# A change to a kernel

A Trainium2 kernel in Tile for eight cores. Each change is traced through the code before it is run; then its result is given, and at the end why.

## The inputs

From the reference program:

~~~python
kernel_name = 'mk_seq_postln_d1_jaxref_r4_98ecc4'
~~~

The reference program's inputs, by name, type and shape, before any split over the cores:

~~~text
L0_attn_hidden: bfloat16 [8, 512, 512]
L0_attn_time_decay: bfloat16 [512]
L0_attn_time_first: bfloat16 [512]
L0_attn_time_mix_key: bfloat16 [1, 1, 512]
L0_attn_time_mix_value: bfloat16 [1, 1, 512]
L0_attn_time_mix_receptance: bfloat16 [1, 1, 512]
L0_attn_Wk: bfloat16 [512, 512]
L0_attn_Wv: bfloat16 [512, 512]
L0_attn_Wr: bfloat16 [512, 512]
L0_attn_Wo: bfloat16 [512, 512]
L0_ffn_router_w: bfloat16 [8, 512]
L0_ffn_down_w: bfloat16 [8, 16, 512]
L0_ffn_up_w: bfloat16 [8, 512, 16]
~~~

## The kernel

This version passes the check below. Parts that the changes do not touch are left out, as marked.

~~~python
import heapq
import random
from concourse import mybir, bass
from concourse.libnrt import PhysicalAddress, get_dma_mask_from_physical, logical_to_physical_core_id
from concourse.masks import make_identity
A = mybir.AluOpType
AF = mybir.ActivationFunctionType
F32 = mybir.dt.float32
BF = mybir.dt.bfloat16
ET = mybir.EngineType
T = 512
H = 512
NC = 4
TC = 128
NT = T // TC
NEG = -1.0e38
RHO_MAX = 22.0
R_MAX = 20.0
S_MAX = 40.0
EPS = 1e-5
BANKS = 7
ROUNDS = 600
FILL = [13.6 + 0.3 * n for n in range(8)] + [46.0 + 0.8 * n for n in range(18)]
def input_shard_spec():
    return {"L0_attn_hidden": (("core_a", "core_b", "hbm"), None, None)}
class Op:
    __slots__ = ("engs", "reads", "writes", "fn", "preds", "succs", "prio", "n", "bank", "boost")
class Plan:
    LAT = 0.15
    PENALTY = {"V": 0.6}
    def __init__(self, arrivals):
        self.ops = []
        self.arrivals = arrivals
        self.group = ""
    def op(self, engs, reads, writes, fn, bank=None):
        o = Op()
        o.engs, o.reads, o.writes, o.fn, o.bank, o.boost = engs, list(reads), list(writes), fn, bank, self.group
        o.n = len(self.ops)
        self.ops.append(o)
    def link(self):
        ops = self.ops
        self.users = users = {}
        last_w, readers = {}, {}
        for o in ops:
            o.preds, o.succs = set(), set()
            for r in o.reads:
# ... lines 47 to 49 left out
            for w in o.writes:
                if w in last_w:
                    o.preds.add(last_w[w])
                for p in readers.get(w, []):
                    if p is not o:
                        o.preds.add(p)
                last_w[w] = o
                readers[w] = []
# ... lines 58 to 60 left out
            for p in o.preds:
                p.succs.add(o)
        for o in reversed(ops):
            o.prio = min(o.engs.values()) + max([s.prio + self.LAT for s in o.succs], default=0.0)
    def order(self, key):
        ops, users = self.ops, self.users
        free, busy = BANKS, {}
        left = {}
        for o in ops:
            if o.bank:
                left[o.bank] = len(users[o.bank])
        done, start = {}, {}
        npred = {o.n: len(o.preds) for o in ops}
        ready_at = {}
        for o in ops:
            if not o.preds:
                ready_at[o.n] = max([self.arrivals.get(r, 0.0) for r in o.reads], default=0.0)
        eng_free = {}
        pend = set(ready_at)
        events = [0.0]
        released = []
        seq = []
        t = 0.0
        while pend or len(seq) < len(ops):
# ... lines 85 to 93 left out
            while again:
                again = False
                cand = sorted((n for n in pend if ready_at[n] <= t + 1e-9), key=lambda n: (-key[n], n))
                for n in cand:
                    o = ops[n]
                    if o.bank and o.bank not in busy and free <= 0:
                        continue
                    best = min(o.engs, key=lambda e: max(eng_free.get(e, 0.0), t) + o.engs[e] + self.PENALTY.get(e, 0.0))
                    if eng_free.get(best, 0.0) > t + 1e-9:
                        continue
                    c = o.engs[best]
                    if o.bank and o.bank not in busy:
                        busy[o.bank] = True
                        free -= 1
                    eng_free[best] = t + c
                    seq.append((t, n, best))
                    pend.discard(n)
                    heapq.heappush(events, t + c)
# ... lines 112 to 117 left out
                    for s in sorted(o.succs, key=lambda q: q.n):
                        npred[s.n] -= 1
                        ready_at[s.n] = max(ready_at.get(s.n, 0.0), t + c + self.LAT)
                        if npred[s.n] == 0:
                            a = max([self.arrivals.get(r, 0.0) for r in s.reads], default=0.0)
                            ready_at[s.n] = max(ready_at[s.n], a)
                            pend.add(s.n)
                            heapq.heappush(events, ready_at[s.n])
                    again = True
                    break
            for n in pend:
                if ready_at[n] > t:
                    heapq.heappush(events, ready_at[n])
        return t, seq
    def search(self, rounds):
        self.link()
        rng = random.Random(1)
        names = sorted({o.boost for o in self.ops})
        best = None
        cur = {g: 0.0 for g in names}
        noise = [0.0] * len(self.ops)
        for i in range(rounds):
            trial, tn = dict(cur), list(noise)
            if i:
                if rng.random() < 0.5:
                    g = rng.choice(names)
                    trial[g] += rng.gauss(0, 3.0)
                else:
                    for _ in range(rng.randint(1, 8)):
                        tn[rng.randrange(len(tn))] += rng.gauss(0, 3.0)
            end, seq = self.order([o.prio + trial[o.boost] + tn[o.n] for o in self.ops])
            if best is None or end <= best[0]:
                best = (end, seq)
                cur, noise = trial, tn
        return best
    def issue(self):
        for t, n, e in self.search(ROUNDS)[1]:
            if self.ops[n].fn is not None:
                self.ops[n].fn(e)
def kernel(tc, ins, outs):
    nc = tc.nc
    V, S, P, PE, SP = nc.vector, nc.scalar, nc.gpsimd, nc.tensor, nc.sync
    out = outs[0]
    x_d = ins["L0_attn_hidden"]
    S.preload_act_table_set("natural_log_exp_and_others")
    with (
        tc.sbuf_pool(name="const", bufs=1) as cp,
        tc.psum_pool(name="ps", bufs=1) as pp,
        nc.allow_low_precision(reason="bf16 intermediates"),
    ):
        sb = {}
        def st(name, shape, dt=BF):
            sb[name] = cp.tile(shape, dt, name=name)
            return sb[name]
        x = st("x", [128, NT, H])
        w = {nm: st(nm, [128, NC, H]) for nm in ("Wk", "Wv", "Wr", "Wo")}
        vec, vec2 = st("vec", [12, 128]), st("vec2", [8, 128])
        dwn, rwn, upn = st("dwn", [128, H]), st("rwn", [8, H]), st("upn", [128, NC, 8, 16])
        def rows(nm):
            ap = ins["L0_attn_" + nm]
            ap = ap[0, 0, :] if len(ap.shape) == 3 else ap[:]
            return ap.rearrange("(c p) -> c p", p=128)
        def loadw(nm, lo=0, hi=H):
            SP.dma_start(out=w[nm][:, :, lo:hi], in_=ins["L0_attn_" + nm].rearrange("(c p) f -> p c f", p=128)[:, :, lo:hi])
        SP.dma_start(out=x[:, 0, :], in_=x_d[0, 0:128, :])
        S.dma_start(out=vec[0:4, :], in_=rows("time_mix_key"))
        SP.dma_start(out=x[:, 1, :], in_=x_d[0, 128:256, :])
        loadw("Wk", 0, 256)
        S.dma_start(out=vec[4:8, :], in_=rows("time_mix_value"))
        S.dma_start(out=vec[8:12, :], in_=rows("time_mix_receptance"))
        S.dma_start(out=vec2[4:8, :], in_=rows("time_first"))
        SP.dma_start(out=vec2[0:4, :], in_=rows("time_decay"))
        loadw("Wk", 256, 512)
        loadw("Wv")
        loadw("Wr")
        for j in range(2, NT):
            SP.dma_start(out=x[:, j, :], in_=x_d[0, 128 * j:128 * j + 128, :])
        loadw("Wo")
        SP.dma_start(out=dwn[:], in_=ins["L0_ffn_down_w"].rearrange("e i h -> (e i) h"))
        SP.dma_start(out=rwn[:], in_=ins["L0_ffn_router_w"][:, :])
        for e in range(8):
            SP.dma_start(out=upn[:, :, e, :], in_=ins["L0_ffn_up_w"][e].rearrange("(c p) i -> p c i", p=128))
        arrivals = {"x0": 12.5, "x1": 12.6, "Wk0": 13.5, "Wk1": 14.3, "vec": 13.5, "vec2": 14.2, "Wv": 16.0, "Wr": 17.6, "x2": 18.0, "x3": 18.4,
                    "Wo": 20.0, "dwn": 20.5, "upn": 23.0}
        pl = Plan(arrivals)
        op = pl.op
        ident = st("ident", [128, 128])
        make_identity(nc, ident[:])
        zero = st("zero", [128, 512])
        V.memset(zero[:], 0.0)
        c20 = st("c20", [128, 1], F32)
        V.memset(c20[:], R_MAX)
        c22 = st("c22", [128, 1], F32)
        V.memset(c22[:], RHO_MAX)
        ceps = st("ceps", [128, 1], F32)
        V.memset(ceps[:], EPS)
        tdl = st("tdl", [128, 128])
        V.memset(tdl[:], 0.0)
        ones = st("ones", [128, 128])
        V.memset(ones[:], 1.0 / H)
        HT = st("HT", [128, NC, T + 1])
        HD, HK, HV, HR, Y = (st(nm, [128, NC, T]) for nm in ("HD", "HK", "HV", "HR", "Y"))
        MX, NU, DE = (st(nm, [128, NC, T + 1]) for nm in ("MX", "NU", "DE"))
# ... lines 221 to 225 left out
        P.tensor_scalar(out=nident[:], in0=ident[:], scalar1=-1.0, scalar2=0.0, op0=A.mult, op1=A.add)
        sel = st("sel", [128, NC, 256])
        P.tensor_tensor(out=sel[:], in0=ident[:, 0:4].unsqueeze(2).to_broadcast([128, NC, 256]),
                        in1=ident[:, 32:36].unsqueeze(2).to_broadcast([128, NC, 256]), op=A.add)
        EV = {"V": V, "P": P}
        bank = {}
        def ps(key, shape, dt):
            if key not in bank:
                bank[key] = pp.tile(shape, dt, name=key, tag="b", bufs=BANKS)
            return bank[key]
        def evac(e, out, in_, scale=1.0):
            if e == "S":
                S.activation(out=out, in_=in_, func=AF.Copy, scale=scale)
            elif scale == 1.0:
                V.tensor_copy(out=out, in_=in_)
            else:
                V.tensor_scalar(out=out, in0=in_, scalar1=scale, scalar2=None, op0=A.mult)
        pw = pp.tile([128, 512], F32, name="pw", tag="w", bufs=1)
        for n in range(8):
            PE.matmul(pw[:], lhsT=zero[:, 0:128], rhs=zero[:], start=True, stop=True)
        cv = st("cv", [128, 12], F32)
        td, tfc, tde, tp = st("td", [128, NC], F32), st("tfc", [128, NC], F32), st("tde", [4, 128], F32), st("tp", [128, NC], F32)
        op({"PE": 0.12}, ["vec"], ["pv"], lambda e: PE.transpose(ps("pv", [128, 12], BF)[:], vec[:], ident[0:12, 0:12]), bank="pv")
        op({"V": 0.08}, ["pv"], ["cv"], lambda e: V.tensor_copy(out=cv[:], in_=bank["pv"][:]))
        op({"PE": 0.12}, ["vec2"], ["pv2"], lambda e: PE.transpose(ps("pv2", [128, 8], BF)[:], vec2[:], ident[0:8, 0:8]), bank="pv2")
        op({"S": 0.06}, ["pv2"], ["tp"], lambda e: S.activation(out=tp[:], in_=bank["pv2"][:, 0:4], func=AF.Exp))
        op({"V": 0.07}, ["pv2"], ["tfc"], lambda e: V.tensor_copy(out=tfc[:], in_=bank["pv2"][:, 4:8]))
        op({"V": 0.07}, ["tp"], ["td"], lambda e: V.tensor_scalar(out=td[:], in0=tp[:], scalar1=-1.0, scalar2=None, op0=A.mult))
        op({"S": 0.2}, ["vec2"], ["tde"], lambda e: S.activation(out=tde[:], in_=vec2[0:4, :], func=AF.Exp))
        op({"V": 0.135}, ["tde"], ["tdl0"], lambda e: V.tensor_scalar(out=tdl[0:4, :], in0=tde[:], scalar1=-1.0, scalar2=None, op0=A.mult))
        op({"V": 0.2}, ["tde", "tdl0"], ["tdl"], lambda e: V.scalar_tensor_tensor(out=tdl[32:36, :], in0=tde[:], scalar=-1.0, in1=tdl[0:4, :], op0=A.mult, op1=A.subtract))
        def trans(j):
            def mm(e):
                t = ps(f"ph{j}", [128, NC, TC], BF)
                for c in range(NC):
                    PE.transpose(t[:, c, :], x[:, j, 128 * c:128 * c + 128], ident[:])
            op({"PE": 0.27}, [f"x{j}"], [f"ph{j}"], mm, bank=f"ph{j}")
            op({"S": 0.48, "V": 0.335}, [f"ph{j}"], [f"HT{j}"],
               lambda e: evac(e, HT[:, :, TC * j + 1:TC * j + 1 + TC], bank[f"ph{j}"][:]))
        def hts(t0, tn):
            return [f"HT{j}" for j in range(max(0, (t0 - 1) // TC), (t0 + tn - 1) // TC + 1)]
        def diff(t0, tn, eng):
            op({eng: tn * 4 * (0.00215 if eng == "P" else 0.0006)}, hts(t0, tn), [f"HD{t0}"],
               lambda e: EV[eng].tensor_tensor(out=HD[:, :, t0:t0 + tn], in0=HT[:, :, t0 + 1:t0 + 1 + tn], in1=HT[:, :, t0:t0 + tn], op=A.subtract))
        def mix(n, M, t0, tn, eng):
            for i in range(NC):
                def f(e, i=i):
                    o, d, m = M[:, i, t0:t0 + tn], HD[:, i, t0:t0 + tn], cv[:, 4 * n + i:4 * n + i + 1]
                    if e == "S":
                        S.activation(out=o, in_=d, func=AF.Copy, scale=m)
                    else:
                        EV[e].tensor_scalar(out=o, in0=d, scalar1=m, scalar2=1.0, op0=A.mult, op1=A.mult)
                op({"P": 0.23 + tn * 0.00085, "V": 0.14 if tn == 128 else 0.2, "S": 0.14 + tn * 0.00105}, [f"HD{t0}", "cv"], [f"M{n}{i}@{t0}"], f)
            op({"P": tn * 4 * 0.00215, "V": tn * 4 * 0.0006}, [f"M{n}{i}@{t0}" for i in range(NC)] + hts(t0, tn), [f"M{n}@{t0}"],
               lambda e: EV[e].tensor_tensor(out=M[:, :, t0:t0 + tn], in0=M[:, :, t0:t0 + tn], in1=HT[:, :, t0:t0 + tn], op=A.add))
        wak = st("wak", [128, NC, H])
        def prescale_k(h):
            for c in range(NC):
                def f(e, c=c):
                    o, i, m = wak[:, c, 256 * h:256 * h + 256], w["Wk"][:, c, 256 * h:256 * h + 256], cv[:, c:c + 1]
                    if e == "S":
                        S.activation(out=o, in_=i, func=AF.Copy, scale=m)
                    else:
                        EV[e].tensor_scalar(out=o, in0=i, scalar1=m, scalar2=1.0, op0=A.mult, op1=A.mult)
                op({"V": 0.2, "S": 0.4, "P": 0.45}, [f"Wk{h}", "cv"], [f"wak{h}{c}"], f)
        DR, UP, dr, dm = st("DR", [128, NC, 137]), st("UP", [128, H]), st("dr", [128, NC, 136]), st("dm", [128, 136])
        V.memset(DR[:, :, 136:137], -1.0 / H)
        def ffn_weights():
            pl.group = "ffn"
            def mm(e):
                pd = ps("pd", [128, NC, 136], BF)
                for c in range(NC):
                    PE.transpose(pd[:, c, 0:128], dwn[:, 128 * c:128 * c + 128], ident[:])
                    PE.transpose(pd[:, c, 128:136], rwn[:, 128 * c:128 * c + 128], ident[0:8, 0:8])
            op({"PE": 0.5}, ["dwn"], ["pd"], mm, bank="pd")
            def ev(e):
                evac(e, dr[:, :, 0:128], bank["pd"][:, :, 0:128], -1.0)
                evac(e, dr[:, :, 128:136], bank["pd"][:, :, 128:136])
            op({"S": 0.56, "V": 0.42}, ["pd"], ["dr"], ev)
            def mm2(e):
                pm = ps("pm", [128, 136], F32)
                for c in range(NC):
                    PE.matmul(pm[:], lhsT=ones[:], rhs=dr[:, c, :], start=(c == 0), stop=(c == NC - 1))
            op({"PE": 0.3}, ["dr"], ["pm"], mm2, bank="pm")
            op({"S": 0.2, "V": 0.2}, ["pm"], ["dm"], lambda e: evac(e, dm[:], bank["pm"][:]))
            op({"P": 1.17}, ["dr", "dm"], ["DR"], lambda e: P.tensor_tensor(out=DR[:, :, 0:136], in0=dr[:], in1=dm[:].unsqueeze(1).to_broadcast([128, NC, 136]), op=A.subtract))
            def mm3(e):
                pu = ps("pu", [128, NC, 128], BF)
                for c in range(NC):
                    PE.transpose(pu[:, c, :], upn[:, c, :, :].rearrange("p e i -> p (e i)"), ident[:])
            op({"PE": 0.27}, ["upn"], ["pu"], mm3, bank="pu")
            op({"S": 0.48, "V": 0.335}, ["pu"], ["UP"], lambda e: evac(e, UP[:], bank["pu"][:].rearrange("p c h -> p (c h)"), -1.0))
        class Piece:
            def __init__(self, nm, t0, tn, c0, nch, before, mt):
                self.nm, self.t0, self.tn, self.c0, self.nch, self.before, self.mt = nm, t0, tn, c0, nch, before, mt
                self.cs = range(c0, c0 + nch)
                self.size = nch * tn
            def cur(self, t):
                return t[:, self.c0:self.c0 + self.nch, self.t0 + 1:self.t0 + 1 + self.tn]
            def prv(self, t):
                return t[:, self.c0:self.c0 + self.nch, self.t0:self.t0 + self.tn]
            def tile(self, nm, dt=BF):
                return st(f"{nm}_{self.nm}", [128, self.nch, self.tn], dt)
            def bank(self, nm):
                return ps(f"{nm}_{self.nm}", [128, self.nch, self.tn], F32)
            def keys(self, nm):
                return [f"{nm}{c}_{self.nm}" for c in self.cs]
            def prevs(self, nm):
                return [f"{nm}{c}_{b.nm}" for b in self.before for c in b.cs if c in self.cs]
        def proj(q):
            k = "_" + q.nm
            pl.group = "proj" + q.nm
            r = q.size / 512
            mmc = q.tn * 0.000515
            wks = [f"Wk{h}" for h in range(2) if any(c // 2 == h for c in q.cs)]
            def mv(nm, M, W):
                def f(e):
                    b = q.bank(nm)
                    for n, o in enumerate(q.cs):
                        for i in range(NC):
                            PE.matmul(b[:, n, :], lhsT=w[W][:, i, 128 * o:128 * o + 128], rhs=M[:, i, q.t0:q.t0 + q.tn], start=(i == 0), stop=(i == NC - 1))
                return f
            if q.t0 == 0:
                h = q.c0 // 2
                def mk1(e):
                    b = q.bank("psk")
                    for n, o in enumerate(q.cs):
                        for i in range(NC):
                            PE.matmul(b[:, n, :], lhsT=w["Wk"][:, i, 128 * o:128 * o + 128], rhs=HT[:, i, 0:q.tn], start=(i == 0), stop=False)
                        for i in range(NC):
                            PE.matmul(b[:, n, :], lhsT=wak[:, i, 128 * o:128 * o + 128], rhs=HD[:, i, 0:q.tn], start=False, stop=(i == NC - 1))
                op({"PE": 8 * q.nch * mmc}, wks + hts(0, q.tn) + [f"wak{h}{c}" for c in range(NC)] + [f"HD{q.mt}"], ["psk" + k], mk1, bank="psk" + k)
            else:
                op({"PE": 4 * q.nch * mmc}, wks + [f"M0@{q.mt}"], ["psk" + k], mv("psk", HK, "Wk"), bank="psk" + k)
            q.kb = q.tile("kb")
            op({"S": 0.05 + 0.43 * r, "V": 0.06 + 0.54 * r}, ["psk" + k], ["kb" + k], lambda e: evac(e, q.kb[:], bank["psk" + k][:]))
            op({"PE": 4 * q.nch * mmc}, ["Wv", f"M1@{q.mt}"], ["psv" + k], mv("psv", HV, "Wv"), bank="psv" + k)
            q.vs = q.tile("vs")
            op({"S": 0.05 + 0.43 * r, "V": 0.06 + 0.54 * r}, ["psv" + k], ["vs" + k], lambda e: evac(e, q.vs[:], bank["psv" + k][:]))
            op({"PE": 4 * q.nch * mmc}, ["Wr", f"M2@{q.mt}"], ["psr" + k], mv("psr", HR, "Wr"), bank="psr" + k)
            q.rb, q.er = q.tile("rb", F32), q.tile("er")
            def rclamp(e):
                if e == "S":
                    S.activation(out=q.rb[:], in_=bank["psr" + k][:], func=AF.Relu, bias=c20[:])
                else:
                    V.tensor_scalar(out=q.rb[:], in0=bank["psr" + k][:], scalar1=R_MAX, scalar2=0.0, op0=A.add, op1=A.max)
            op({"S": 0.14 + 0.43 * r, "V": 0.06 + 0.54 * r}, ["psr" + k], ["rb" + k], rclamp)
            op({"S": 0.14 + 0.47 * r}, ["rb" + k], ["er" + k], lambda e: S.activation(out=q.er[:], in_=q.rb[:], func=AF.Exp, scale=-1.0, bias=c20[:]))
            op({"P": 0.1 + 0.48 * r, "V": 0.06 + 0.14 * r}, ["er" + k], ["eq" + k],
               lambda e: EV[e].tensor_scalar(out=q.er[:], in0=q.er[:], scalar1=1.0, scalar2=1.0, op0=A.mult, op1=A.add))
        def wkv(q):
            pl.group = "wkv" + q.nm
            k = "_" + q.nm
            t0, tn, r = q.t0, q.tn, q.size / 512
            sc = 0.11 + tn * 0.00208
            TT = {"V": 0.065 + 0.27 * r, "P": 0.08 + 1.03 * r}
            for n, c in enumerate(q.cs):
                op({"V": sc}, ["kb" + k, "td"] + [p for p in q.prevs("MX") if p.startswith(f"MX{c}_")], [f"MX{c}{k}"],
                   lambda e, n=n, c=c: V.tensor_tensor_scan(out=MX[:, c, t0 + 1:t0 + 1 + tn], data0=td[:, c:c + 1].to_broadcast([128, tn]), data1=q.kb[:, n, :],
                                                            initial=MX[:, c, t0:t0 + 1], op0=A.add, op1=A.max))
            al, be, ra, rho = q.tile("al", F32), q.tile("be"), q.tile("ra", F32), q.tile("rho")
            mxs = q.keys("MX")
            def ma(e):
                b = q.bank("psa")
                PE.matmul(b[:], lhsT=tdl[:], rhs=sel[:, q.c0:q.c0 + q.nch, 0:tn], start=True, stop=False)
                PE.matmul(b[:], lhsT=ident[:], rhs=q.prv(MX), start=False, stop=False)
                PE.matmul(b[:], lhsT=nident[:], rhs=q.cur(MX), start=False, stop=True)
            op({"PE": 0.79 * r}, mxs + ["tdl"], ["psa" + k], ma, bank="psa" + k)
            op({"S": 0.05 + 0.43 * r}, ["psa" + k], ["al" + k], lambda e: S.activation(out=al[:], in_=bank["psa" + k][:], func=AF.Exp))
            rbe = q.tile("rbe", F32)
            def mb(e):
                q.beta_in = rbe
                if e == "P":
                    P.tensor_tensor(out=rbe[:], in0=q.kb[:], in1=q.cur(MX), op=A.subtract)
                else:
                    q.beta_in = b = q.bank("psb")
                    PE.matmul(b[:], lhsT=ident[:], rhs=q.kb[:], start=True, stop=False)
                    PE.matmul(b[:], lhsT=nident[:], rhs=q.cur(MX), start=False, stop=True)
            op({"PE": 0.53 * r, "P": 0.08 + 1.03 * r}, mxs + ["kb" + k], ["psb" + k], mb, bank="psb" + k)
            op({"S": 0.05 + 0.43 * r}, ["psb" + k], ["be" + k], lambda e: S.activation(out=be[:], in_=q.beta_in[:], func=AF.Exp))
            op({"P": 0.08 + 1.03 * r}, ["kb" + k] + mxs, ["rd" + k], lambda e: P.tensor_tensor(out=ra[:], in0=q.kb[:], in1=q.prv(MX), op=A.subtract))
            for n, c in enumerate(q.cs):
                op({"V": 0.07 + tn * 0.00053}, ["rd" + k, "tfc"], [f"ra{n}" + k],
                   lambda e, n=n, c=c: V.tensor_scalar(out=ra[:, n, :], in0=ra[:, n, :], scalar1=tfc[:, c:c + 1], scalar2=RHO_MAX, op0=A.add, op1=A.min))
            op({"S": 0.05 + 0.47 * r}, [f"ra{n}" + k for n in range(q.nch)], ["rho" + k], lambda e: S.activation(out=rho[:], in_=ra[:], func=AF.Exp))
            for n, c in enumerate(q.cs):
                op({"V": sc}, ["al" + k, "be" + k] + [p for p in q.prevs("DE") if p.startswith(f"DE{c}_")], [f"DE{c}{k}"],
                   lambda e, n=n, c=c: V.tensor_tensor_scan(out=DE[:, c, t0 + 1:t0 + 1 + tn], data0=al[:, n, :], data1=be[:, n, :],
                                                            initial=DE[:, c, t0:t0 + 1], op0=A.mult, op1=A.add))
            bv, dn, rr, yn = q.tile("bv"), q.tile("dn"), q.tile("rr"), q.tile("yn")
            lg = q.rb
            op(TT, ["be" + k, "vs" + k], ["bv" + k], lambda e: EV[e].tensor_tensor(out=bv[:], in0=be[:], in1=q.vs[:], op=A.mult))
            op(TT, ["rho" + k] + q.keys("DE"), ["dn" + k], lambda e: EV[e].tensor_tensor(out=dn[:], in0=rho[:], in1=q.prv(DE), op=A.add))
            op(TT, ["dn" + k, "eq" + k], ["dd" + k], lambda e: EV[e].tensor_tensor(out=dn[:], in0=dn[:], in1=q.er[:], op=A.mult))
            op({"S": 0.05 + 0.47 * r}, ["dd" + k], ["lg" + k], lambda e: S.activation(out=lg[:], in_=dn[:], func=AF.Ln))
            op({"S": 0.05 + 0.47 * r}, ["lg" + k], ["rr" + k], lambda e: S.activation(out=rr[:], in_=lg[:], func=AF.Exp, scale=-1.0))
            op(TT, ["rho" + k, "vs" + k], ["yr" + k], lambda e: EV[e].tensor_tensor(out=yn[:], in0=rho[:], in1=q.vs[:], op=A.mult))
            for n, c in enumerate(q.cs):
                op({"V": sc}, ["al" + k, "bv" + k] + [p for p in q.prevs("NU") if p.startswith(f"NU{c}_")], [f"NU{c}{k}"],
                   lambda e, n=n, c=c: V.tensor_tensor_scan(out=NU[:, c, t0 + 1:t0 + 1 + tn], data0=al[:, n, :], data1=bv[:, n, :],
                                                            initial=NU[:, c, t0:t0 + 1], op0=A.mult, op1=A.add))
            op(TT, ["yr" + k] + q.keys("NU"), ["yn" + k], lambda e: EV[e].tensor_tensor(out=yn[:], in0=yn[:], in1=q.prv(NU), op=A.add))
            op(TT, ["yn" + k, "rr" + k], ["Y" + k], lambda e: EV[e].tensor_tensor(out=q.prv(Y), in0=yn[:], in1=rr[:], op=A.mult))
        every = [cp.tile([128, 8, H], BF, name=f"every{j}") for j in range(NT)]
        ob = [cp.tile([128, H], BF, name=f"ob{j}") for j in range(NT)]
        def outp(j, ys, direct, last):
# ... lines 432 to 439 left out
            def mz(nm, stop):
                def f(e):
                    b = ps(nm + k, [128, H], F32)
                    PE.matmul(b[:], lhsT=ident[:], rhs=x[:, j, :], start=True, stop=False)
                    for i in range(NC):
                        PE.matmul(b[:], lhsT=Y[:, i, TC * j:TC * j + TC], rhs=w["Wo"][:, i, :], start=False, stop=(stop and i == NC - 1))
                return f
            if direct:
                def mt(e):
                    b = ps("pt" + k, [128, NC, TC], F32)
                    for o in range(NC):
                        PE.matmul(b[:, o, :], lhsT=x[:, j, 128 * o:128 * o + 128], rhs=ident[:], start=True, stop=False)
                        for i in range(NC):
                            PE.matmul(b[:, o, :], lhsT=w["Wo"][:, i, 128 * o:128 * o + 128], rhs=Y[:, i, TC * j:TC * j + TC], start=False, stop=(i == NC - 1))
                op({"PE": 1.32}, ["Wo", f"x{j}"] + ys, ["pt" + k], mt, bank="pt" + k)
                op({"PE": 1.32}, ["Wo", f"x{j}"] + ys, ["p1" + k], mz("p2", False), bank="p2" + k)
            else:
                op({"PE": 1.32}, ["Wo", f"x{j}"] + ys, ["pz" + k], mz("pz", True), bank="pz" + k)
                op({"S": 0.48, "V": 0.6}, ["pz" + k], ["zb" + k], lambda e: evac(e, zb[:], bank["pz" + k][:]))
                def mt(e):
                    b = ps("pt" + k, [128, NC, TC], BF)
                    for c in range(NC):
                        PE.transpose(b[:, c, :], zb[:, 128 * c:128 * c + 128], ident[:])
                op({"PE": 0.27}, ["zb" + k], ["pt" + k], mt, bank="pt" + k)
            op({"S": 0.48, "V": 0.6 if direct else 0.335}, ["pt" + k], ["zt" + k], lambda e: evac(e, zt[:], bank["pt" + k][:]))
            def mf(e):
                b = ps("pf" + k, [128, 288], F32)
                for o in range(NC):
                    PE.matmul(b[:, 128:256], lhsT=zt[:, o, :], rhs=zt[:, o, :], start=(o == 0), stop=(o == NC - 1))
                for o in range(NC):
                    PE.matmul(b[:, 0:128], lhsT=zt[:, o, :], rhs=DR[:, o, 0:128], start=(o == 0), stop=(o == NC - 1))
                for o in range(NC):
                    PE.matmul(b[:, 256:265], lhsT=zt[:, o, :], rhs=DR[:, o, 128:137], start=(o == 0), stop=(o == NC - 1))
            op({"PE": 0.75}, ["zt" + k, "DR"], ["pf" + k], mf, bank="pf" + k)
            negm, ss, msq, nbias, nbe = (sm[:, n:n + 1] for n in range(8, 13))
            op({"V": 0.07}, ["pf" + k], ["negm" + k], lambda e: V.tensor_copy(out=negm, in_=pf(264, 265)))
            op({"V": 0.26}, ["pf" + k], ["ss" + k],
               lambda e: V.scalar_tensor_tensor(out=jk[:], in0=pf(128, 256), scalar=1.0 / H, in1=ident[:], op0=A.mult, op1=A.mult, accum_out=ss))
            op({"S": 0.1}, ["negm" + k], ["msq" + k], lambda e: S.activation(out=msq, in_=negm, func=AF.Square))
            op({"V": 0.07}, ["msq" + k], ["nbias" + k], lambda e: V.tensor_scalar(out=nbias, in0=msq, scalar1=-1.0, scalar2=EPS, op0=A.mult, op1=A.add))
            op({"S": 0.19}, ["ss" + k, "nbias" + k], ["lnv" + k], lambda e: S.activation(out=lnv, in_=ss, func=AF.Ln, bias=nbias))
            op({"V": 0.13}, ["ss" + k, "nbias" + k], ["eb" + k], lambda e: V.tensor_scalar(out=eb, in0=ss, scalar1=nbias, scalar2=EPS, op0=A.add, op1=A.mult))
            op({"S": 0.1}, ["lnv" + k], ["rstd" + k], lambda e: S.activation(out=rstd, in_=lnv, func=AF.Exp, scale=-0.5))
            pf = lambda lo, hi: bank["pf" + k][:, lo:hi]
            op({"V": 0.08}, ["pf" + k], ["m8" + k], lambda e: V.max(out=m8[:], in_=pf(256, 264)))
            op({"V": 0.13}, ["m8" + k, "rstd" + k], ["nb" + k], lambda e: V.tensor_scalar(out=nb, in0=m8[:, 0:1], scalar1=rstd, scalar2=-1.0, op0=A.mult, op1=A.mult))
            op({"V": 0.26}, ["pf" + k, "rstd" + k], ["ea" + k], lambda e: V.tensor_scalar(out=e1[:], in0=pf(0, 128), scalar1=rstd, scalar2=S_MAX, op0=A.mult, op1=A.min))
            op({"S": 0.2}, ["ea" + k], ["eb1" + k], lambda e: S.activation(out=e1[:], in_=e1[:], func=AF.Exp))
            op({"S": 0.34}, ["pf" + k, "nb" + k], ["ee" + k], lambda e: S.activation(out=ee[:], in_=pf(256, 264), func=AF.Exp, scale=rstd, bias=nb, accum_out=zs))
            op({"S": 0.2}, ["eb1" + k], ["ec" + k], lambda e: S.activation(out=e1[:], in_=e1[:], func=AF.Ln, bias=1.0))
            op({"S": 0.2}, ["ec" + k], ["ed" + k], lambda e: S.activation(out=e1[:], in_=e1[:], func=AF.Exp, scale=-1.0))
            def gates(e):
                V.reciprocal(out=rz, in_=zs)
                V.scalar_tensor_tensor(out=gm[:], in0=pf(256, 264), scalar=m8[:, 1:2], in1=ee[:], op0=A.is_ge, op1=A.mult)
            op({"V": 0.22}, ["ee" + k, "m8" + k], ["gm" + k], gates)
            op({"V": 0.27}, ["gm" + k, "pf" + k], ["hg" + k],
               lambda e: V.scalar_tensor_tensor(out=hg[:], in0=pf(0, 128).rearrange("p (e i) -> p e i", e=8), scalar=rz,
                                                in1=gm[:].unsqueeze(2).to_broadcast([128, 8, 16]), op0=A.mult, op1=A.mult))
            op({"V": 0.2}, ["hg" + k, "ed" + k], ["ag" + k], lambda e: V.tensor_tensor(out=ag[:], in0=hg[:].rearrange("p e i -> p (e i)"), in1=e1[:], op=A.mult))
            op({"PE": 0.07}, ["ag" + k], ["pg" + k], lambda e: PE.transpose(ps("pg" + k, [128, 128], BF)[:], ag[:], ident[:]), bank="pg" + k)
            op({"V": 0.13, "S": 0.18}, ["pg" + k], ["agt" + k], lambda e: evac(e, agt[:], bank["pg" + k][:]))
            def m2(e):
                b = ps("p2" + k, [128, H], F32)
                if not direct:
                    PE.matmul(b[:], lhsT=ident[:], rhs=zb[:], start=True, stop=False)
                PE.matmul(b[:], lhsT=agt[:], rhs=UP[:], start=False, stop=True)
            if direct:
                op({"PE": 0.27}, ["agt" + k, "p1" + k, "UP"], ["p2" + k], m2, bank="p2" + k)
            else:
                op({"PE": 0.53}, ["agt" + k, "zb" + k, "UP"], ["p2" + k], m2, bank="p2" + k)
            def stats2(e):
                V.bn_stats(out=bs2[:], in_=bank["p2" + k][:])
                V.bn_aggr(out=mv2[:], in_=bs2[:])
# ... lines 513 to 523 left out
        with tc.collective(replica_groups=[list(range(8))], shared_outs=[e[:] for e in every], sems=NT) as cc:
            def send(j):
                t0 = TC * j
                def f(e):
                    for arm in tc.SwitchCoreId([ET.Pool, ET.SP], n=128):
                        rank = arm.logical % 8
                        root = arm.logical - rank
                        if rank == 0:
                            if j == 0:
                                cc.wait_entry_barrier(synchronizes=[every[0][:]])
                            SP.dma_start(out=out[0, t0:t0 + TC, :], in_=ob[j][:])
                            cc.wait_inc(cc.sems[j], 3 * 16 + 4 * 8, acquire=[every[j][:]])
                            SP.dma_start(out=out[1:, t0:t0 + TC, :].rearrange("r p f -> p r f"), in_=every[j][:, 1:, :])
                        else:
                            tp = logical_to_physical_core_id(root, 0)
                            pa = PhysicalAddress.from_phys(tp)
                            mask = get_dma_mask_from_physical(arm.pa.phys, tp)
                            cc.remote_dma(every[j][:, rank, :], ob[j][:], remote_sem=cc.sems[j], pid=pa.pnc, routing_id=pa.rid, dma_engine_mask=mask)
                op({"P": 0.5}, [f"ob{j}"] + ([f"sent{j - 1}"] if j else []), [f"sent{j}"], f)
                op({f"recv{j}": 3.0}, [f"sent{j}"], [f"recv{j}"], None)
                op({"store": 3.0}, [f"recv{j}"] + ([f"store{j - 1}"] if j else []), [f"store{j}"], None)
            qa = Piece("a", 0, 256, 0, 2, [], 0)
            qb = Piece("b", 0, 256, 2, 2, [], 0)
            qc = Piece("c", 256, 128, 0, 4, [qa, qb], 256)
            qd = Piece("d", 384, 128, 0, 4, [qc], 384)
            for j in range(NT):
                trans(j)
            diff(0, 256, "V")
            prescale_k(0)
            prescale_k(1)
            mix(1, HV, 0, 256, "V")
            mix(2, HR, 0, 256, "P")
            for t0 in (256, 384):
                diff(t0, 128, "P")
                mix(0, HK, t0, 128, "P")
                mix(1, HV, t0, 128, "P")
                mix(2, HR, t0, 128, "P")
            for q in (qa, qb, qc, qd):
                proj(q)
                wkv(q)
            ffn_weights()
            outp(0, ["Y_a", "Y_b"], False, False)
            outp(1, ["Y_a", "Y_b"], False, False)
            outp(2, ["Y_c"], False, False)
            outp(3, ["Y_d"], True, True)
            for j in range(NT):
                send(j)
            pl.group = "fill"
            for n, t in enumerate(FILL):
                arrivals[f"fill{n}"] = t
                op({"PE": 0.27}, [f"fill{n}"], [f"filled{n}"], lambda e: PE.matmul(pw[:], lhsT=zero[:, 0:128], rhs=zero[:], start=True, stop=True))
            with tc.manual_schedule(engines={ET.PE, ET.Activation, ET.DVE, ET.Pool}):
                pl.issue()
~~~

## The check

Each version is built for the chip and then run in the instruction-level simulator with its race detector on. The run must end, and the outputs must be finite and agree with the reference within bounds. A version can fail by a data race, a semaphore race, a deadlock, NaN or inf, wrong values, a read of memory that it has not written, or a refusal by the build. The simulator fills memory that was never written with NaN and refuses most reads of bytes that still belong to an earlier tile. Tile gives a tile its slot at its first write; tiles of one tag take their slots in the order in which the code first writes them, while other ready work may be reordered; a deadlock over slots is found when the kernel is built.

## Change 1, to the kernel above

~~~diff
--- before.py
+++ after.py
@@ -27,7 +27,6 @@
     __slots__ = ("engs", "reads", "writes", "fn", "preds", "succs", "prio", "n", "bank", "boost")
 class Plan:
     LAT = 0.15
-    PENALTY = {"V": 0.6}
     def __init__(self, arrivals):
         self.ops = []
         self.arrivals = arrivals
@@ -62,7 +61,7 @@
                 p.succs.add(o)
         for o in reversed(ops):
             o.prio = min(o.engs.values()) + max([s.prio + self.LAT for s in o.succs], default=0.0)
-    def order(self, key):
+    def order(self, key, pen):
         ops, users = self.ops, self.users
         free, busy = BANKS, {}
         left = {}
@@ -98,7 +97,7 @@
                     o = ops[n]
                     if o.bank and o.bank not in busy and free <= 0:
                         continue
-                    best = min(o.engs, key=lambda e: max(eng_free.get(e, 0.0), t) + o.engs[e] + self.PENALTY.get(e, 0.0))
+                    best = min(o.engs, key=lambda e: max(eng_free.get(e, 0.0), t) + o.engs[e] + pen.get(e, 0.0))
                     if eng_free.get(best, 0.0) > t + 1e-9:
                         continue
                     c = o.engs[best]
@@ -135,17 +134,19 @@
         names = sorted({o.boost for o in self.ops})
         best = None
         cur = {g: 0.0 for g in names}
+        cur.update({"*V": 0.6, "*P": 0.0, "*S": 0.0, "*PE": 0.0})
+        knobs = list(cur)
         noise = [0.0] * len(self.ops)
         for i in range(rounds):
             trial, tn = dict(cur), list(noise)
             if i:
                 if rng.random() < 0.5:
-                    g = rng.choice(names)
-                    trial[g] += rng.gauss(0, 3.0)
+                    g = rng.choice(knobs)
+                    trial[g] += rng.gauss(0, 0.3 if g[0:1] == "*" else 3.0)
                 else:
                     for _ in range(rng.randint(1, 8)):
                         tn[rng.randrange(len(tn))] += rng.gauss(0, 3.0)
-            end, seq = self.order([o.prio + trial[o.boost] + tn[o.n] for o in self.ops])
+            end, seq = self.order([o.prio + trial[o.boost] + tn[o.n] for o in self.ops], {g[1:]: v for g, v in trial.items() if g[0:1] == "*"})
             if best is None or end <= best[0]:
                 best = (end, seq)
                 cur, noise = trial, tn
@@ -171,7 +172,7 @@
             return sb[name]
         x = st("x", [128, NT, H])
         w = {nm: st(nm, [128, NC, H]) for nm in ("Wk", "Wv", "Wr", "Wo")}
-        vec, vec2 = st("vec", [12, 128]), st("vec2", [8, 128])
+        veck, vec2, vecv = st("veck", [4, 128]), st("vec2", [8, 128]), st("vecv", [8, 128])
         dwn, rwn, upn = st("dwn", [128, H]), st("rwn", [8, H]), st("upn", [128, NC, 8, 16])
         def rows(nm):
             ap = ins["L0_attn_" + nm]
@@ -179,26 +180,28 @@
             return ap.rearrange("(c p) -> c p", p=128)
         def loadw(nm, lo=0, hi=H):
             SP.dma_start(out=w[nm][:, :, lo:hi], in_=ins["L0_attn_" + nm].rearrange("(c p) f -> p c f", p=128)[:, :, lo:hi])
-        SP.dma_start(out=x[:, 0, :], in_=x_d[0, 0:128, :])
-        S.dma_start(out=vec[0:4, :], in_=rows("time_mix_key"))
-        SP.dma_start(out=x[:, 1, :], in_=x_d[0, 128:256, :])
+        def loadx(j):
+            SP.dma_start(out=x[:, j, :], in_=x_d[0, 128 * j:128 * j + 128, :])
+        loadx(0)
+        S.dma_start(out=veck[:], in_=rows("time_mix_key"))
         loadw("Wk", 0, 256)
-        S.dma_start(out=vec[4:8, :], in_=rows("time_mix_value"))
-        S.dma_start(out=vec[8:12, :], in_=rows("time_mix_receptance"))
+        loadw("Wk", 256, 512)
+        S.dma_start(out=vec2[0:4, :], in_=rows("time_decay"))
         S.dma_start(out=vec2[4:8, :], in_=rows("time_first"))
-        SP.dma_start(out=vec2[0:4, :], in_=rows("time_decay"))
-        loadw("Wk", 256, 512)
+        S.dma_start(out=vecv[0:4, :], in_=rows("time_mix_value"))
+        S.dma_start(out=vecv[4:8, :], in_=rows("time_mix_receptance"))
+        loadx(1)
+        loadx(2)
         loadw("Wv")
         loadw("Wr")
-        for j in range(2, NT):
-            SP.dma_start(out=x[:, j, :], in_=x_d[0, 128 * j:128 * j + 128, :])
+        loadx(3)
         loadw("Wo")
         SP.dma_start(out=dwn[:], in_=ins["L0_ffn_down_w"].rearrange("e i h -> (e i) h"))
         SP.dma_start(out=rwn[:], in_=ins["L0_ffn_router_w"][:, :])
         for e in range(8):
             SP.dma_start(out=upn[:, :, e, :], in_=ins["L0_ffn_up_w"][e].rearrange("(c p) i -> p c i", p=128))
-        arrivals = {"x0": 12.5, "x1": 12.6, "Wk0": 13.5, "Wk1": 14.3, "vec": 13.5, "vec2": 14.2, "Wv": 16.0, "Wr": 17.6, "x2": 18.0, "x3": 18.4,
-                    "Wo": 20.0, "dwn": 20.5, "upn": 23.0}
+        arrivals = {"x0": 12.3, "veck": 12.5, "Wk0": 13.4, "Wk1": 14.2, "vec2": 14.0, "x1": 14.5, "x2": 14.9, "vecv": 15.3, "Wv": 16.5, "Wr": 18.1, "x3": 18.5,
+                    "Wo": 20.1, "dwn": 20.6, "upn": 23.2}
         pl = Plan(arrivals)
         op = pl.op
         ident = st("ident", [128, 128])
@@ -245,8 +248,10 @@
             PE.matmul(pw[:], lhsT=zero[:, 0:128], rhs=zero[:], start=True, stop=True)
         cv = st("cv", [128, 12], F32)
         td, tfc, tde, tp = st("td", [128, NC], F32), st("tfc", [128, NC], F32), st("tde", [4, 128], F32), st("tp", [128, NC], F32)
-        op({"PE": 0.12}, ["vec"], ["pv"], lambda e: PE.transpose(ps("pv", [128, 12], BF)[:], vec[:], ident[0:12, 0:12]), bank="pv")
-        op({"V": 0.08}, ["pv"], ["cv"], lambda e: V.tensor_copy(out=cv[:], in_=bank["pv"][:]))
+        op({"PE": 0.12}, ["veck"], ["pv"], lambda e: PE.transpose(ps("pv", [128, 4], BF)[:], veck[:], ident[0:4, 0:4]), bank="pv")
+        op({"V": 0.08}, ["pv"], ["cv0"], lambda e: V.tensor_copy(out=cv[:, 0:4], in_=bank["pv"][:]))
+        op({"PE": 0.12}, ["vecv"], ["pv3"], lambda e: PE.transpose(ps("pv3", [128, 8], BF)[:], vecv[:], ident[0:8, 0:8]), bank="pv3")
+        op({"V": 0.08}, ["pv3"], ["cv1", "cv2"], lambda e: V.tensor_copy(out=cv[:, 4:12], in_=bank["pv3"][:]))
         op({"PE": 0.12}, ["vec2"], ["pv2"], lambda e: PE.transpose(ps("pv2", [128, 8], BF)[:], vec2[:], ident[0:8, 0:8]), bank="pv2")
         op({"S": 0.06}, ["pv2"], ["tp"], lambda e: S.activation(out=tp[:], in_=bank["pv2"][:, 0:4], func=AF.Exp))
         op({"V": 0.07}, ["pv2"], ["tfc"], lambda e: V.tensor_copy(out=tfc[:], in_=bank["pv2"][:, 4:8]))
@@ -264,10 +269,10 @@
                lambda e: evac(e, HT[:, :, TC * j + 1:TC * j + 1 + TC], bank[f"ph{j}"][:]))
         def hts(t0, tn):
             return [f"HT{j}" for j in range(max(0, (t0 - 1) // TC), (t0 + tn - 1) // TC + 1)]
-        def diff(t0, tn, eng):
-            op({eng: tn * 4 * (0.00215 if eng == "P" else 0.0006)}, hts(t0, tn), [f"HD{t0}"],
-               lambda e: EV[eng].tensor_tensor(out=HD[:, :, t0:t0 + tn], in0=HT[:, :, t0 + 1:t0 + 1 + tn], in1=HT[:, :, t0:t0 + tn], op=A.subtract))
-        def mix(n, M, t0, tn, eng):
+        def diff(t0, tn):
+            op({"P": tn * 4 * 0.00215, "V": 0.05 + tn * 4 * 0.00054}, hts(t0, tn), [f"HD{t0}"],
+               lambda e: EV[e].tensor_tensor(out=HD[:, :, t0:t0 + tn], in0=HT[:, :, t0 + 1:t0 + 1 + tn], in1=HT[:, :, t0:t0 + tn], op=A.subtract))
+        def mix(n, M, t0, tn):
             for i in range(NC):
                 def f(e, i=i):
                     o, d, m = M[:, i, t0:t0 + tn], HD[:, i, t0:t0 + tn], cv[:, 4 * n + i:4 * n + i + 1]
@@ -275,19 +280,9 @@
                         S.activation(out=o, in_=d, func=AF.Copy, scale=m)
                     else:
                         EV[e].tensor_scalar(out=o, in0=d, scalar1=m, scalar2=1.0, op0=A.mult, op1=A.mult)
-                op({"P": 0.23 + tn * 0.00085, "V": 0.14 if tn == 128 else 0.2, "S": 0.14 + tn * 0.00105}, [f"HD{t0}", "cv"], [f"M{n}{i}@{t0}"], f)
+                op({"P": 0.23 + tn * 0.00085, "V": 0.14 if tn == 128 else 0.2, "S": 0.14 + tn * 0.00105}, [f"HD{t0}", f"cv{n}"], [f"M{n}{i}@{t0}"], f)
             op({"P": tn * 4 * 0.00215, "V": tn * 4 * 0.0006}, [f"M{n}{i}@{t0}" for i in range(NC)] + hts(t0, tn), [f"M{n}@{t0}"],
                lambda e: EV[e].tensor_tensor(out=M[:, :, t0:t0 + tn], in0=M[:, :, t0:t0 + tn], in1=HT[:, :, t0:t0 + tn], op=A.add))
-        wak = st("wak", [128, NC, H])
-        def prescale_k(h):
-            for c in range(NC):
-                def f(e, c=c):
-                    o, i, m = wak[:, c, 256 * h:256 * h + 256], w["Wk"][:, c, 256 * h:256 * h + 256], cv[:, c:c + 1]
-                    if e == "S":
-                        S.activation(out=o, in_=i, func=AF.Copy, scale=m)
-                    else:
-                        EV[e].tensor_scalar(out=o, in0=i, scalar1=m, scalar2=1.0, op0=A.mult, op1=A.mult)
-                op({"V": 0.2, "S": 0.4, "P": 0.45}, [f"Wk{h}", "cv"], [f"wak{h}{c}"], f)
         DR, UP, dr, dm = st("DR", [128, NC, 137]), st("UP", [128, H]), st("dr", [128, NC, 136]), st("dm", [128, 136])
         V.memset(DR[:, :, 136:137], -1.0 / H)
         def ffn_weights():
@@ -345,18 +340,7 @@
                         for i in range(NC):
                             PE.matmul(b[:, n, :], lhsT=w[W][:, i, 128 * o:128 * o + 128], rhs=M[:, i, q.t0:q.t0 + q.tn], start=(i == 0), stop=(i == NC - 1))
                 return f
-            if q.t0 == 0:
-                h = q.c0 // 2
-                def mk1(e):
-                    b = q.bank("psk")
-                    for n, o in enumerate(q.cs):
-                        for i in range(NC):
-                            PE.matmul(b[:, n, :], lhsT=w["Wk"][:, i, 128 * o:128 * o + 128], rhs=HT[:, i, 0:q.tn], start=(i == 0), stop=False)
-                        for i in range(NC):
-                            PE.matmul(b[:, n, :], lhsT=wak[:, i, 128 * o:128 * o + 128], rhs=HD[:, i, 0:q.tn], start=False, stop=(i == NC - 1))
-                op({"PE": 8 * q.nch * mmc}, wks + hts(0, q.tn) + [f"wak{h}{c}" for c in range(NC)] + [f"HD{q.mt}"], ["psk" + k], mk1, bank="psk" + k)
-            else:
-                op({"PE": 4 * q.nch * mmc}, wks + [f"M0@{q.mt}"], ["psk" + k], mv("psk", HK, "Wk"), bank="psk" + k)
+            op({"PE": 4 * q.nch * mmc}, wks + [f"M0@{q.mt}"], ["psk" + k], mv("psk", HK, "Wk"), bank="psk" + k)
             q.kb = q.tile("kb")
             op({"S": 0.05 + 0.43 * r, "V": 0.06 + 0.54 * r}, ["psk" + k], ["kb" + k], lambda e: evac(e, q.kb[:], bank["psk" + k][:]))
             op({"PE": 4 * q.nch * mmc}, ["Wv", f"M1@{q.mt}"], ["psv" + k], mv("psv", HV, "Wv"), bank="psv" + k)
@@ -462,38 +446,42 @@
                         PE.transpose(b[:, c, :], zb[:, 128 * c:128 * c + 128], ident[:])
                 op({"PE": 0.27}, ["zb" + k], ["pt" + k], mt, bank="pt" + k)
             op({"S": 0.48, "V": 0.6 if direct else 0.335}, ["pt" + k], ["zt" + k], lambda e: evac(e, zt[:], bank["pt" + k][:]))
-            def mf(e):
-                b = ps("pf" + k, [128, 288], F32)
+            def mg(e):
+                b = ps("pg0" + k, [128, 288], F32)
                 for o in range(NC):
                     PE.matmul(b[:, 128:256], lhsT=zt[:, o, :], rhs=zt[:, o, :], start=(o == 0), stop=(o == NC - 1))
                 for o in range(NC):
-                    PE.matmul(b[:, 0:128], lhsT=zt[:, o, :], rhs=DR[:, o, 0:128], start=(o == 0), stop=(o == NC - 1))
+                    PE.matmul(b[:, 256:265], lhsT=zt[:, o, :], rhs=DR[:, o, 128:137], start=(o == 0), stop=(o == NC - 1))
+            op({"PE": 0.4}, ["zt" + k, "DR"], ["pg0" + k], mg, bank="pg0" + k)
+            def mf(e):
+                b = ps("pe" + k, [128, 128], F32)
                 for o in range(NC):
-                    PE.matmul(b[:, 256:265], lhsT=zt[:, o, :], rhs=DR[:, o, 128:137], start=(o == 0), stop=(o == NC - 1))
-            op({"PE": 0.75}, ["zt" + k, "DR"], ["pf" + k], mf, bank="pf" + k)
+                    PE.matmul(b[:], lhsT=zt[:, o, :], rhs=DR[:, o, 0:128], start=(o == 0), stop=(o == NC - 1))
+            op({"PE": 0.27}, ["zt" + k, "DR"], ["pe" + k], mf, bank="pe" + k)
+            pf = lambda lo, hi: bank["pg0" + k][:, lo:hi]
+            pe = lambda: bank["pe" + k][:]
             negm, ss, msq, nbias, nbe = (sm[:, n:n + 1] for n in range(8, 13))
-            op({"V": 0.07}, ["pf" + k], ["negm" + k], lambda e: V.tensor_copy(out=negm, in_=pf(264, 265)))
-            op({"V": 0.26}, ["pf" + k], ["ss" + k],
+            op({"V": 0.07}, ["pg0" + k], ["negm" + k], lambda e: V.tensor_copy(out=negm, in_=pf(264, 265)))
+            op({"V": 0.26}, ["pg0" + k], ["ss" + k],
                lambda e: V.scalar_tensor_tensor(out=jk[:], in0=pf(128, 256), scalar=1.0 / H, in1=ident[:], op0=A.mult, op1=A.mult, accum_out=ss))
             op({"S": 0.1}, ["negm" + k], ["msq" + k], lambda e: S.activation(out=msq, in_=negm, func=AF.Square))
             op({"V": 0.07}, ["msq" + k], ["nbias" + k], lambda e: V.tensor_scalar(out=nbias, in0=msq, scalar1=-1.0, scalar2=EPS, op0=A.mult, op1=A.add))
             op({"S": 0.19}, ["ss" + k, "nbias" + k], ["lnv" + k], lambda e: S.activation(out=lnv, in_=ss, func=AF.Ln, bias=nbias))
             op({"V": 0.13}, ["ss" + k, "nbias" + k], ["eb" + k], lambda e: V.tensor_scalar(out=eb, in0=ss, scalar1=nbias, scalar2=EPS, op0=A.add, op1=A.mult))
             op({"S": 0.1}, ["lnv" + k], ["rstd" + k], lambda e: S.activation(out=rstd, in_=lnv, func=AF.Exp, scale=-0.5))
-            pf = lambda lo, hi: bank["pf" + k][:, lo:hi]
-            op({"V": 0.08}, ["pf" + k], ["m8" + k], lambda e: V.max(out=m8[:], in_=pf(256, 264)))
+            op({"V": 0.08}, ["pg0" + k], ["m8" + k], lambda e: V.max(out=m8[:], in_=pf(256, 264)))
             op({"V": 0.13}, ["m8" + k, "rstd" + k], ["nb" + k], lambda e: V.tensor_scalar(out=nb, in0=m8[:, 0:1], scalar1=rstd, scalar2=-1.0, op0=A.mult, op1=A.mult))
-            op({"V": 0.26}, ["pf" + k, "rstd" + k], ["ea" + k], lambda e: V.tensor_scalar(out=e1[:], in0=pf(0, 128), scalar1=rstd, scalar2=S_MAX, op0=A.mult, op1=A.min))
+            op({"V": 0.26}, ["pe" + k, "rstd" + k], ["ea" + k], lambda e: V.tensor_scalar(out=e1[:], in0=pe(), scalar1=rstd, scalar2=S_MAX, op0=A.mult, op1=A.min))
             op({"S": 0.2}, ["ea" + k], ["eb1" + k], lambda e: S.activation(out=e1[:], in_=e1[:], func=AF.Exp))
-            op({"S": 0.34}, ["pf" + k, "nb" + k], ["ee" + k], lambda e: S.activation(out=ee[:], in_=pf(256, 264), func=AF.Exp, scale=rstd, bias=nb, accum_out=zs))
+            op({"S": 0.34}, ["pg0" + k, "nb" + k], ["ee" + k], lambda e: S.activation(out=ee[:], in_=pf(256, 264), func=AF.Exp, scale=rstd, bias=nb, accum_out=zs))
             op({"S": 0.2}, ["eb1" + k], ["ec" + k], lambda e: S.activation(out=e1[:], in_=e1[:], func=AF.Ln, bias=1.0))
             op({"S": 0.2}, ["ec" + k], ["ed" + k], lambda e: S.activation(out=e1[:], in_=e1[:], func=AF.Exp, scale=-1.0))
             def gates(e):
                 V.reciprocal(out=rz, in_=zs)
                 V.scalar_tensor_tensor(out=gm[:], in0=pf(256, 264), scalar=m8[:, 1:2], in1=ee[:], op0=A.is_ge, op1=A.mult)
             op({"V": 0.22}, ["ee" + k, "m8" + k], ["gm" + k], gates)
-            op({"V": 0.27}, ["gm" + k, "pf" + k], ["hg" + k],
-               lambda e: V.scalar_tensor_tensor(out=hg[:], in0=pf(0, 128).rearrange("p (e i) -> p e i", e=8), scalar=rz,
+            op({"V": 0.27}, ["gm" + k, "pe" + k], ["hg" + k],
+               lambda e: V.scalar_tensor_tensor(out=hg[:], in0=pe().rearrange("p (e i) -> p e i", e=8), scalar=rz,
                                                 in1=gm[:].unsqueeze(2).to_broadcast([128, 8, 16]), op0=A.mult, op1=A.mult))
             op({"V": 0.2}, ["hg" + k, "ed" + k], ["ag" + k], lambda e: V.tensor_tensor(out=ag[:], in0=hg[:].rearrange("p e i -> p (e i)"), in1=e1[:], op=A.mult))
             op({"PE": 0.07}, ["ag" + k], ["pg" + k], lambda e: PE.transpose(ps("pg" + k, [128, 128], BF)[:], ag[:], ident[:]), bank="pg" + k)
@@ -542,29 +530,24 @@
                 op({"P": 0.5}, [f"ob{j}"] + ([f"sent{j - 1}"] if j else []), [f"sent{j}"], f)
                 op({f"recv{j}": 3.0}, [f"sent{j}"], [f"recv{j}"], None)
                 op({"store": 3.0}, [f"recv{j}"] + ([f"store{j - 1}"] if j else []), [f"store{j}"], None)
-            qa = Piece("a", 0, 256, 0, 2, [], 0)
-            qb = Piece("b", 0, 256, 2, 2, [], 0)
-            qc = Piece("c", 256, 128, 0, 4, [qa, qb], 256)
-            qd = Piece("d", 384, 128, 0, 4, [qc], 384)
+            qa = Piece("a", 0, 128, 0, 4, [], 0)
+            qb = Piece("b", 128, 256, 0, 2, [qa], 128)
+            qc = Piece("c", 128, 256, 2, 2, [qa], 128)
+            qd = Piece("d", 384, 128, 0, 4, [qb, qc], 384)
             for j in range(NT):
                 trans(j)
-            diff(0, 256, "V")
-            prescale_k(0)
-            prescale_k(1)
-            mix(1, HV, 0, 256, "V")
-            mix(2, HR, 0, 256, "P")
-            for t0 in (256, 384):
-                diff(t0, 128, "P")
-                mix(0, HK, t0, 128, "P")
-                mix(1, HV, t0, 128, "P")
-                mix(2, HR, t0, 128, "P")
+            for t0, tn in ((0, 128), (128, 256), (384, 128)):
+                diff(t0, tn)
+                mix(0, HK, t0, tn)
+                mix(1, HV, t0, tn)
+                mix(2, HR, t0, tn)
             for q in (qa, qb, qc, qd):
                 proj(q)
                 wkv(q)
             ffn_weights()
-            outp(0, ["Y_a", "Y_b"], False, False)
-            outp(1, ["Y_a", "Y_b"], False, False)
-            outp(2, ["Y_c"], False, False)
+            outp(0, ["Y_a"], False, False)
+            outp(1, ["Y_b", "Y_c"], False, False)
+            outp(2, ["Y_b", "Y_c"], False, False)
             outp(3, ["Y_d"], True, True)
             for j in range(NT):
                 send(j)
~~~

### Trace

1. The hunks in order.
 - `PENALTY` is removed; `order(self, key, pen)` takes per-engine penalties, and `search` adds knobs `"*V"`, `"*P"`, `"*S"`, `"*PE"`.
 - SBUF `vec` [12,128] becomes `veck` [4,128] and `vecv` [8,128]; loads are reordered, `loadx` is added and `arrivals` is rewritten.
 - `cv` is filled by two transposes, banks `pv` [128,4] and `pv3` [128,8], under keys `cv0`, `cv1`, `cv2`.
 - `diff` and `mix` lose their unused or fixed engine argument; `diff` may run on P or V.
 - `wak`, `prescale_k` and `mk1` go; every `psk` uses `mv("psk", HK, "Wk")`.
 - `mf` splits into `mg` (bank `pg0`, [128,288]) and `mf` (bank `pe`, [128,128]); readers are rekeyed.
 - Pieces become a: t 0-127, 4 channels; b: 128-383, channels 0-1; c: 128-383, channels 2-3; d: 384-511, 4 channels. Calls of `diff`, `mix` and `outp` follow.

2. Search. `trial[o.boost]` still finds its group, since `cur` keeps all names. The empty group name gives `g[0:1] == ""`, not an index error. The dictionary passed strips the star, so `pen.get("V")` starts at 0.6 as before. Keys such as `recv0` fall to 0.0. Can a negative penalty stall the loop? The chosen engine may be busy, but its finish time was pushed by `heapq.heappush(events, t + c)`, so time moves on. Part of `order` is left out; nothing printed there conflicts.

3. Loads and `cv`. `veck[:]` receives 4 rows of 128, `vecv[0:4]` and `vecv[4:8]` the other two vectors, and `vec2` both halves. Transpose of [4,128] with `ident[0:4, 0:4]` gives [128,4] in BF: an even run of 2-byte elements from a bank start, which the Trainium skill's PSUM page says lands at its own addresses. `pv3` has 8 elements, also even. Copies write `cv[:, 0:4]` and `cv[:, 4:12]`. `mix` reads `4 * n + i`: n=0 gives 0-3 (`cv0`), n=1 gives 4-7, n=2 gives 8-11 (`cv1`, `cv2`). No printed reader of key `cv` or `vec` remains. Closed.

4. Input keys for the new time split. `hts(0,128)` is range(0,1): HT0. `hts(128,256)` is range(0,3): HT0, HT1, HT2. `hts(384,128)` is range(2,4): HT2, HT3. HT column t+1 holds token t, so differencing 128-383 reads columns 128-384, from trans 0, 1, 2. That matches. Column 0 is set up in left-out lines that the change does not touch, and the old `diff(0, 256)` read it too. HK, formerly unfilled for 0-255, now gets `mix(0, HK, 0, 128)` and the part from 128. Pieces name `mt` 0, 128, 128, 384, the very suffixes of `M{n}@{t0}`.

5. Does dropping `mk1` change the value? The old sum was Wk·HT plus (cv·Wk)·HD; the new is Wk·(cv·HD + HT). The same expression, and the same path c and d used before. Rounding differs only by bf16 intermediates. Closed by `op=A.add` in `mix`.

6. Piece state. a writes MX, DE, NU columns 1-128. b and c start from column 128 and write 129-384 in disjoint channels. d starts at 384. `prevs` gives b: `MX0_a`, `MX1_a`; c: `MX2_a`, `MX3_a`; d: `MX0_b`, `MX1_b`, `MX2_c`, `MX3_c`. Each scan waits on its own channel's predecessor. `q.prv(MX)` of b reads column 128, ordered through b's own scan. Y regions are 0-127, 128-383 and 384-511. `outp(1)` and `outp(2)` wait on both `Y_b` and `Y_c`, `outp(0)` on `Y_a`, `outp(3)` on `Y_d`. Closed.

7. Shapes and space. 4·128·4 and 2·256·4 are both 2048 bytes, one PSUM bank. `sel[:, 0:4, 0:128]` and `sel[:, 2:4, 0:256]` lie inside [128,4,256]. Piece tiles keep 512 elements each; `wak` frees 4 KiB. PSUM is 7 tag `b` slots plus `pw`: 8 banks, unchanged.

8. The split statistics bank. `mg` runs the Gram group on columns 128-255 to completion, then a group on 256-264 with its own start. The PSUM page says a first matmul clears the bits over the bank but not the data, so the finished Gram values stay. Columns 0-127 and 265-287 are never read. `pe` is a full group of four on its own bank. Readers: `pf(264,265)`, `pf(128,256)` and `pf(256,264)` stay inside what was written; `pe()` serves `e1` and `hg`. Each V operation takes one PSUM tensor. Names: `pg0`+k against `pg`+k would clash only if two k differed by a leading 0; k itself is left out.

9. Bank lifetimes in the plan. `gates` reads `pf(256, 264)`, bank `pg0`, but its op lists only `["ee" + k, "m8" + k]`. Before, `hg` listed `pf` and followed `gm`, so the plan held the bank past `gates`. Now `hg` lists `pe`, and the last listed reader of `pg0` is `ee`. The plan may therefore count `pg0` free once `ee` ends, one operation early. Does this corrupt the data? No: Tile tracks the real read by `gates`, and releases the tile only after all its accessors. The values are ready, since `ee` follows `pg0`.

10. Can it deadlock instead? Suppose the plan hands the eighth real tile to a PE op X issued before `gates`. X waits for a slot until `gates` on V retires. `gates` needs only `ee` and `m8`, both issued earlier. A cycle needs a V instruction dependent on X placed before `gates` in V's fixed order, or something reached through such a chain. `gm` becomes ready 0.15 after `ee` ends; X must run at least 0.07 and its reader waits another 0.15, so `gates` is ready first. It would have to lose V to higher-keyed work long enough, with all seven slots in use.

11. How likely is that? Priorities include the store chain of 3.0 per tile, so `gm` of tile 0 carries about 12 more behind it, and tile 1 about 9; both rank near or above d's scans. Tile 2 ranks lower. By these times the projections have mostly left their banks, and the live ones are psa and psb of d and a few of each `outp`. The window is real, but it needs full occupancy and an inversion on V together. The search result cannot be computed by hand, so this remains possible, not certain.

12. Sends. `send` is untouched, and `ob` and `every` keep their indices; the waited value `3 * 16 + 4 * 8` meets the same senders. Nothing there moves except planned time.

13. Weighing. No data, value, operand or space fault was found. The riskiest new access is `gates` reading `pg0` past its planned life; the data side closes on Tile's tracking of the actual read, and the deadlock side is only a narrow possibility over slots. The forecast is a pass, with a build-time deadlock as the main alternative.

Verdict before the run: it passes the check (chance of passing: 70 in 100).

### Result

The version passed the check.

## Why change 1 passed

A near version read memory that it had not written, or went out of bounds:

~~~text
concourse.bass_interp.WorkerFailure: Worker process crashed during simulation: 1 (exit code 1), 2 (exit code 1), 3 (exit code 1), 4 (exit code 1), 5 (exit code 1), 6 (exit code 1), 7 (exit code 1), 8 (exit code 1)
Worker 1 raised RuntimeError: Attempt to read data for sbuf tensor sm_0_254 (id: 105) accessed memory that's uninitialized
(The other workers' errors are in this exception's `raised`, and on stderr.)
~~~

From that version to this one:

~~~diff
--- before.py
+++ after.py
@@ -461,4 +461,13 @@
             pf = lambda lo, hi: bank["pg0" + k][:, lo:hi]
             pe = lambda: bank["pe" + k][:]
+            negm, ss, msq, nbias, nbe = (sm[:, n:n + 1] for n in range(8, 13))
+            op({"V": 0.07}, ["pg0" + k], ["negm" + k], lambda e: V.tensor_copy(out=negm, in_=pf(264, 265)))
+            op({"V": 0.26}, ["pg0" + k], ["ss" + k],
+               lambda e: V.scalar_tensor_tensor(out=jk[:], in0=pf(128, 256), scalar=1.0 / H, in1=ident[:], op0=A.mult, op1=A.mult, accum_out=ss))
+            op({"S": 0.1}, ["negm" + k], ["msq" + k], lambda e: S.activation(out=msq, in_=negm, func=AF.Square))
+            op({"V": 0.07}, ["msq" + k], ["nbias" + k], lambda e: V.tensor_scalar(out=nbias, in0=msq, scalar1=-1.0, scalar2=EPS, op0=A.mult, op1=A.add))
+            op({"S": 0.19}, ["ss" + k, "nbias" + k], ["lnv" + k], lambda e: S.activation(out=lnv, in_=ss, func=AF.Ln, bias=nbias))
+            op({"V": 0.13}, ["ss" + k, "nbias" + k], ["eb" + k], lambda e: V.tensor_scalar(out=eb, in0=ss, scalar1=nbias, scalar2=EPS, op0=A.add, op1=A.mult))
+            op({"S": 0.1}, ["lnv" + k], ["rstd" + k], lambda e: S.activation(out=rstd, in_=lnv, func=AF.Exp, scale=-0.5))
             op({"V": 0.08}, ["pg0" + k], ["m8" + k], lambda e: V.max(out=m8[:], in_=pf(256, 264)))
             op({"V": 0.13}, ["m8" + k, "rstd" + k], ["nb" + k], lambda e: V.tensor_scalar(out=nb, in0=m8[:, 0:1], scalar1=rstd, scalar2=-1.0, op0=A.mult, op1=A.mult))
~~~

The place most easily broken is the per-tile scratch `sm`, whose columns are filled one at a time by separate ops. In this version each column that a printed line reads has a printed writer. `negm, ss, msq, nbias, nbe = (sm[:, n:n + 1] for n in range(8, 13))` names columns 8 to 12. Then `V.tensor_copy(out=negm, in_=pf(264, 265))` and `accum_out=ss` fill two of them from bank `pg0`, and `msq`, `nbias`, `lnv`, `eb` and `rstd` follow. The reader `scalar1=rstd` in the `nb` op comes after all of these but `eb` through the key `"rstd" + k`.

The near version lacked exactly these lines. Its run stopped with "Attempt to read data for sbuf tensor sm_0_254 (id: 105) accessed memory that's uninitialized". The message names the tensor, not the reading instruction. The likely reader is `nb`, or `ea`, taking `rstd`, which nothing printed then wrote; the line that defines `rstd` is left out, so that it is a column of `sm` is inferred. In `link`, the body of the loop over `o.reads` is left out; a key without a writer probably ordered nothing.

The deciding rule comes from the check as described and the message: most reads of memory never written are refused, this one of `sm_0_254` among them. Splitting `mf` is safe because `mg` writes columns 128-255 and 256-264, which are all that `pf` reads, and `pe` holds the other 128.

On a chip. No chip run of this version is shown, and a pass in the simulator leaves that open.

The trace in hindsight. Step 8 came closest: it matched the readers of `pg0` and `pe` to written columns. It did not follow the rewritten chain through `sm` to `rstd`, the near version's fault.

Step 10's "`gates` needs only `ee` and `m8`, both issued earlier" holds for the ops: `gates` also reads `zs` through `V.reciprocal(out=rz, in_=zs)`, but the `ee` op writes it by `accum_out=zs`.

The possible early bank release of steps 9 to 11 is in the passing version: the `gm` op still lists no `pg0`. The build met no deadlock on the searched order; other orders are not run. Steps 2 and 9 lean on left-out lines of `order`, and step 8 on an unseen `k`.

To carry over. When a bank is split and its readers are rekeyed, check that every scratch column read later (here `sm`, through `rstd`) still has a printed writer, besides checking the bank's own columns.
